# A change to a kernel

A Trainium2 kernel in raw Bass. Each change is traced through the code before it is run; then its result is given, and at the end why.

## The inputs

From the reference program:

~~~python
kernel_name = 'mk_seq_preln_d1_jaxref_r4_23bb2a'
~~~

The reference program's inputs, by name, type and shape:

~~~text
L0_attn_x: float32 [8, 512, 256]
L0_attn_Wq: float32 [256, 256]
L0_attn_bq: float32 [256]
L0_attn_Wk: float32 [256, 256]
L0_attn_bk: float32 [256]
L0_attn_Wv: float32 [256, 256]
L0_attn_bv: float32 [256]
L0_attn_Wo: float32 [256, 256]
L0_attn_bo: float32 [256]
L0_ffn_router_w: float32 [256, 8]
L0_ffn_router_b: float32 [8]
L0_ffn_w_c_fc: float32 [8, 256, 1024]
L0_ffn_b_c_fc: float32 [8, 1, 1024]
L0_ffn_w_gate: float32 [8, 256, 1024]
L0_ffn_b_gate: float32 [8, 1, 1024]
L0_ffn_w_c_proj: float32 [8, 1024, 256]
L0_ffn_b_c_proj: float32 [8, 1, 256]
~~~

## The kernel

This version passes the check below. Parts that the changes do not touch are left out, as marked.

~~~python
import concourse.bass as bass
from concourse import mybir
from contextlib import ExitStack
import numpy as np
F32 = mybir.dt.float32
F32R = mybir.dt.float32r
BF16 = mybir.dt.bfloat16
I32 = mybir.dt.int32
ALU = mybir.AluOpType
ACT = mybir.ActivationFunctionType
AXX = mybir.AxisListType.X
P = 128
BATCH, T, C = 8, 512, 256
TT = T // P
# ... lines 15 to 70 left out
        return self.nc.alloc_sbuf_tensor_at(name, shape, dt, offset=offset, align_bytes=4)[:]
def set_apart(nc, ctx, name, size):
    place = nc.sbuf_base, nc.sbuf_base + size
    ctx.enter_context(nc.sbuf_tensor(name, [P, size // 4], F32))
    assert nc.sbuf_base == place[1]
    return place
def attention_phase(nc, d, rt, block, outer):
    ctx = ExitStack()
    with ctx:
        def sb(name, shape, dt=F32):
            return ctx.enter_context(nc.sbuf_tensor(name, shape, dt))
        def sem(name):
            rt[name] = outer.enter_context(nc.semaphore(name))
            return rt[name]
        early, late, kept = (Region(nc, rt[name]) for name in ("early", "late", "kept"))
        rope_table = early.take("rope_table", [P, 2 * T])
        cos, sin = rope_table[:, COS:COS + T], rope_table[:, SIN:SIN + T]
        consts = kept.take("consts_sb", [P, NCONST - 2 * T])
        ident = consts[:, IDENT - 2 * T:IDENT - 2 * T + P]
        rank = consts[:, RANK - 2 * T:RANK - 2 * T + E]
        rt["ident"] = ident
        rt["index"] = consts[:, INDEX - 2 * T:INDEX - 2 * T + 1]
        ident_bf = sb("ident_bf", [P, P], BF16)
        causal_bf = sb("causal_bf", [P, P], BF16)
        later_bf = sb("later_bf", [P, P], BF16)
        tri_bf = kept.take("tri_bf", [P, P], BF16)
        ones_bf = kept.take("ones_bf", [P, P], BF16)
        zeros = early.take("zeros", [P, NSLOT * C // P // FILLS])
        wq = [early.take(f"wq_{part}", [P, CK, C], F32R) for part in ("hi", "lo")]
        wk = [early.take(f"wk_{part}", [P, CK, C], F32R) for part in ("hi", "lo")]
        wv = [early.take(f"wv_{part}", [P, CK, C], F32R) for part in ("hi", "lo")]
        wr = kept.take("wr", [P, CK, 32])
        bqk = sb("bqk", [P, 4])
        bv_all = sb("bv_all", [P, C])
        bo_all = kept.take("bo_all", [P, C])
        rb_all = kept.take("rb_all", [P, E])
        attn = late.take("attn", [P, TT, C])
        attnT = late.take("attnT", [P, CK, T])
        xr = late.take("xr", [P, TT, C])
        pv_sb = late.take("pv_sb", [P, T])
        wo = late.take("wo", [P, CK, C])
        hT = late.take("hT", [P, CK, T])
        x1 = late.take("x1", [P, TT, C])
        raw_q, raw_k = (late.take(f"raw_{side}", [P, CK, C]) for side in "qk")
        raw_v = Region(nc, (late.at, late.end)).take("raw_v", [P, CK, C])
        hn = Region(nc, (late.at - 4 * CK * C * 2, late.end)).take("hn", [P, 2, TT, C])
        x_in = early.take("x_in", [P, TT, C])
        stats1 = sb("stats1", [P, TT, 6])
        mv1 = sb("mv1", [P, TT, 2])
        rs1 = sb("rs1", [P, 3, TT])
        xn = early.take("xn", [P, TT, C])
        xnT = [early.take(f"xnT_{part}", [P, CK, T], F32R) for part in ("hi", "lo")]
        qk_b = early.take("qk_b", [P, 2, T])
        rope_c = early.take("rope_c", [P, 2, T])
        rope_s = early.take("rope_s", [P, 2, T])
        hilo = early.take("hilo", [P, 4, 2, T], F32R)
        v_sb = sb("v_sb", [P, 2, TT, HEADS, DH + 1])
        qst = sb("qst", [ROWS, NG, GH, T], F32R)
        kst = sb("kst", [ROWS, NG, GH, T], F32R)
        mx = sb("mx", [P, 2, GH, TT])
        negmax = sb("negmax", [TT * GH, 2, P], F32R)
        probs = sb("probs", [P, 2, GH, T])
        rden = kept.take("rden", [P, TT, GH])
        stats2 = kept.take("stats2", [P, TT, 6])
        mv2 = kept.take("mv2", [P, TT, 2])
        rs2 = kept.take("rs2", [P, 3, TT])
        lgT = kept.take("lgT", [P, P])
        logits = kept.take("logits", [P, TT, E])
        top = kept.take("top", [P, 2, TT])
        picked = kept.take("picked", [P, 2, TT])
        eq = kept.take("eq", [P, TT, E])
        onehot = kept.take("onehot", [P, TT, K, E])
        onehot_bf = kept.take("onehot_bf", [P, TT, K, E], BF16)
        posm = kept.take("posm", [P, TT, K, E])
        pos = kept.take("pos", [P, TT, K])
        over = kept.take("over", [P, TT, K])
        slot_f = kept.take("slot_f", [P, TT, K])
        base = kept.take("base", [P, 1])
        put_at = kept.take("put_at", [P, 2, TT * K], I32)
        dlt = kept.take("dlt", [P, TT])
# ... lines 151 to 156 stand in the diff
        w_high = sem("w_high")
        ld_x, ld_xr, st_x1 = sem("ld_x"), sem("ld_xr"), sem("st_x1")
        st_hilo = [sem(f"st_hilo{c}") for c in range(CK)]
        ld_stack = [sem(f"ld_stack{g}") for g in range(NG)]
        ld_max = sem("ld_max")
        st_zero = sem("st_zero")
        st_tok = rt["st_tok"] = [sem(f"st_tok{i}") for i in range(2)]
        made, z_ready = sem("made"), sem("z_ready")
        ld_ones, wr_set = sem("ld_ones"), sem("wr_set")
        p1_done, p2_done, pv_done = sem("p1_done"), sem("p2_done"), sem("pv_done")
        maxT_done, atT_done = sem("maxT_done"), sem("atT_done")
        xT_done, qk_done, v_done = sem("xT_done"), sem("qk_done"), sem("v_done")
        oT_done, o_done, hT_done = sem("oT_done"), sem("o_done"), sem("hT_done")
        lt_done, lg_done, pf_done = sem("lt_done"), sem("lg_done"), sem("pf_done")
        exp_done, negmax_out, pv_out = sem("exp_done"), sem("negmax_out"), sem("pv_out")
        xl_out, w_split = sem("xl_out"), sem("w_split")
        xT_out, qk_out, oT_out, hT_out = sem("xT_out"), sem("qk_out"), sem("oT_out"), sem("hT_out")
        lt_out, ex_done = sem("lt_out"), sem("ex_done")
        red_done, at_out, v_out = sem("red_done"), sem("at_out"), sem("v_out")
        o_out, lg_out, pf_out = sem("o_out"), sem("lg_out"), sem("pf_out")
        mv1_done, mv2_done, xn_done, h_done = sem("mv1_done"), sem("mv2_done"), sem("xn_done"), sem("h_done")
        sin_done, rope_done, oh_done, dlt_done, put_done = (sem("sin_done"), sem("rope_done"), sem("oh_done"),
                                                            sem("dlt_done"), sem("put_done"))
        rs1_done, rs2_done = sem("rs1_done"), sem("rs2_done")
        cos_done, hilo_done, xr_done = sem("cos_done"), sem("hilo_done"), sem("xr_done")
        dve_step, newton1, newton2 = sem("dve_step"), sem("newton1"), sem("newton2")
        hilo_half = sem("hilo_half")
        st_first, ld_first = ([sem(f"{name}{i}") for i in range(2)] for name in ("st_first", "ld_first"))
        sp_passed, dve_passed, pool_passed = sem("sp_passed"), sem("dve_passed"), sem("pool_passed")
        PIECES = {
            (0, 0): ("M", 0), (0, 1): ("H", 0), (0, 2): ("H", 1), (0, 3): ("A", 0), (0, 4): ("L", 0), (0, 5): ("R", 0),
            (0, 6): ("X", 0), (0, 7): ("X", 1),
            (1, 1): ("Q", 0), (1, 2): ("M", 0), (1, 3): ("A", 0), (1, 4): ("Q", 1), (1, 5): ("F", 0),
            (1, 6): ("Q", 2),
            (2, 1): ("Q", 3), (2, 2): ("M", 0), (2, 3): ("A", 0), (2, 4): ("V", 0), (2, 5): ("T", 0),
            (2, 6): ("T", 1),
            (3, 0): ("M", 0), (3, 1): ("O", 0), (3, 2): ("O", 1), (3, 3): ("A", 0),
            (3, 5): ("V", 1),
        }
        M_AT = tuple(next(u for gg, u in PIECES if gg == g and PIECES[gg, u][0] == "M") for g in range(NG))
        V_AT = ((2, 4), (3, 5))
        Q_AT = ((1, 1), (1, 4), (1, 6), (2, 1))
        FIRST = [at for at in sorted(PIECES) if PIECES[at][0] in "XQV"]
        def bank_of(b, g, u):
            if isinstance(b, int) and b == -1:
                return ps[:, FIRST.index((g, u)), :]
            return pvb if isinstance(b, int) and (b, g, u) in SECOND_BANK else misc
        def piece_there(b, g, kind):
            s = 4 * b + g
            return {
                "M": there(s, 1, 32) if isinstance(b, int) else True,
                "A": there(s, 3, 34) if isinstance(b, int) else True,
                "X": there(b, -1, 6), "Q": there(b, -1, 6), "V": there(b, -1, 6),
                "T": there(b, 1, 8), "O": there(b, 1, 8),
                "H": there(b, 2, 9), "L": there(b, 2, 9), "R": there(b, 2, 9), "F": there(b, 2, 9),
            }[kind]
        def freed(b, g, kind, n):
            return {
                "M": (negmax_out, 4 * b + g),
                "A": (at_out, 4 * b + g - 2),
                "X": (xl_out, 2 * b + 2 + n + 1),
                "Q": (qk_out, 4 * b + 4 + n + 1),
                "V": (v_out, 2 * b + 2 + n + 1),
                "T": (oT_out, 2 * b - 2 + n + 1),
                "O": (o_out, 2 * b - 2 + n + 1),
                "H": (hT_out, 2 * (b - 2) + n + 1),
                "L": (lt_out, b - 2 + 1),
                "R": (lg_out, b - 2 + 1),
                "F": (pf_out, b - 2 + 1),
            }[kind]
        def last_piece(b, g, u):
            if isinstance(b, int) and (b == -1 or (b, g, u) in SECOND_BANK):
                return None
            keys = sorted(PIECES)
            at = keys.index((g, u))
            for back in range(1, 2 * len(keys)):
                k = at - back
                bb = b if k >= 0 else b - 1
                gg, uu = keys[k % len(keys)]
                kind, n = PIECES[gg, uu]
# ... lines 237 to 248 left out
        def in_pairs(bank):
            return ps[:, bank, :].rearrange("p (h k) -> p h k", h=2)
        def scores1(u, width):
            if u >= PAIRED:
                return [ps[:, bank, 0:width] for bank in banks1(u)]
# ... lines 254 to 261 left out
        def load_first_stack(eng, n, pair):
            eng.wait_ge(st_first[n], 16)
            heads = slice(2 * pair * T, 2 * (pair + 1) * T)
            for i in range(2):
                q = rt["qk"][0, 0, :, 0:GH * DH, :].rearrange("c (d h) t -> d c (h t)", h=GH)[:, :, heads]
                k = rt["qk"][0, 1, i, 0:GH * DH, :].rearrange("(d c h) t -> d c (h t)", h=GH, c=1)[:, :, heads]\
                    .to_broadcast([DH, 2, 2 * T])
# ... lines 269 to 271 left out
        def _(sp):
# ... lines 273 to 276 left out
                wait(sp, hilo_done, 4 * b + n + 1)
                dst = rt["qk"][b, n % 2, :, bass.ts(n // 2, P), :]
                sp.dma_start(dst.rearrange("h p t -> p h t"), hilo[:, n].bitcast(F32)).then_inc(st_hilo[n // 2], 16)
            def store_first(n, part):
                wait(sp, hilo_done, n + 1)
                side = slice(GH * DH * part, GH * DH * (part + 1))
                dst = rt["qk"][0, n, :, side, :].rearrange("h p t -> p h t")
                sp.dma_start(dst, hilo[side, n].bitcast(F32)).then_inc(st_hilo[0] if part else st_first[n], 16)
            def load_stack(b, g):
                wait_apart(sp, st_hilo[g // 2], 32 * (b + 1), sp_passed)
                wait_apart(sp, p2_done, TILES2 * (4 * b + g - 3), sp_passed)
                group = bass.ts(g, GH * DH)
                for i in range(2):
                    q = rt["qk"][b, 0, :, group, :].rearrange("c (d h) t -> d c (h t)", h=GH)
                    k = rt["qk"][b, 1, i, group, :].rearrange("(d c h) t -> d c (h t)", h=GH, c=1)\
                        .to_broadcast([DH, 2, GH * T])
                    for stack, src in ((qst, q), (kst, k)):
                        rows = stack[2 * DH * i:2 * DH * (i + 1), g].rearrange("r h t -> r (h t)").bitcast(F32)
                        sp.dma_start(rows, src).then_inc(ld_stack[g], 16)
            def send_max(b, g):
                s = 4 * b + g
                wait(sp, negmax_out, s)
                wait(sp, p2_done, TILES2 * (s - 4))
                sp.dma_start(qst[MROW:MROW + 1, (g - 1) % 4].rearrange("r h t -> r (h t)").bitcast(F32),
                             negmax[:, (g - 1) % 2, :].bitcast(F32))\
                    .then_inc(ld_max, 16)
            def body_slot(b, g, u):
                if isinstance(b, int) and (b, g, u) in FIRST_LOAD_AT:
                    rt["load_first_weights"](sp, FIRST_LOAD_AT.index((b, g, u)))
                if u == 0 and g == 0 and there(b, 1, 6):
                    load_x(b + 1)
                if u == 0 and g < 3 and there(b, 1, 7):
                    load_stack(b, g + 1)
                if u == 0 and g == 3 and there(b, 0, 6):
                    load_stack(b + 1, 0)
                if u == M_AT[g] + 1 and piece_there(b, g, "M"):
                    send_max(b, g)
                if (g, u) == ((0, 3) if b > 2 else (1, 4)) and there(b, 1, 8):
                    wait(sp, o_out, 2 * (b - 1))
                    sp.dma_start(xr[:], d["x"][bass.ts(b - 1, T), :].rearrange("(t p) c -> p t c", p=P))\
                        .then_inc(ld_xr, 16)
                if (g, u) in ((1, 7), (2, 2), (2, 4), (3, 1)) and there(b, 0, 6):
                    store_hilo(b + 1, ((1, 7), (2, 2), (2, 4), (3, 1)).index((g, u)))
                if (g, u) == (3, 4) and there(b, 1, 8):
                    wait(sp, o_out, 2 * b)
                    sp.dma_start(rt["x1"][bass.ts(b - 1, T), :].rearrange("(t p) c -> p t c", p=P), x1[:])\
                        .then_inc(st_x1, 16)
            def body(b):
                for g, u in before_late(b):
                    body_slot(b, g, u)
            load_x(0)
            sp.dma_start(consts[:], d["consts"][:, 2 * T:]).then_inc(ld_const, 16)
            for i, (w_sb, name) in enumerate(((raw_q, "wqT"), (raw_k, "wkT"), (raw_v, "wvT"))):
                if i == 2:
                    sp.dma_start(rope_table, d["consts"][:, 0:2 * T]).then_inc(ld_w, 16)
                sp.dma_start(w_sb[:], d[name].rearrange("(k p) n -> p k n", p=P)).then_inc(ld_proj[i], 16)
            sp.dma_start(wo[:], d["woT"].rearrange("(k p) n -> p k n", p=P)).then_inc(ld_w, 16)
            load_x(1)
            store_first(0, 0)
            store_first(1, 0)
            for pair in range(2):
                load_first_stack(sp, 1, pair)
            store_first(0, 1)
            store_first(1, 1)
            for n in range(2, 4):
                store_hilo(0, n)
            for g in range(1, NG):
                load_stack(0, g)
            body(0)
            body(1)
            for b in range(2, 7):
                body(b)
            body(7)
            body(8)
            rt["late_slot"]["sp"] = body_slot
        @block.tensor
        def _(pe):
            mm = nc.tensor.matmul
            def free_banks(s, u, second):
                wait(pe, red_done, 8 * s + u - 1 if there(s, 0, 31) else 8 * 32)
# ... lines 357 to 362 stand in the diff
                    mm(in_pairs(banks1(u)[0])[:, :, bass.ts(i, P)], ident_bf[:],
                       causal_bf[:].unsqueeze(1).to_broadcast([P, 2, P]), start=True, stop=False, skip_group_check=True)
                    return
                for bank in banks1(u):
                    mm(ps[:, bank, bass.ts(i, P)], ident_bf[:], causal_bf[:], start=True, stop=False, skip_group_check=True)
            def mask2(u):
                j = u // 2
                at = P * j - min(P * j, T - 2 * P)
                if u >= PAIRED:
                    mm(in_pairs(banks2(u)[0])[:, :, at:at + P], ident_bf[:], later_bf[:].unsqueeze(1).to_broadcast([P, 2, P]),
                       start=True, stop=False, skip_group_check=True)
                    return
                for bank in banks2(u):
                    mm(ps[:, bank, at:at + P], ident_bf[:], later_bf[:], start=True, stop=False, skip_group_check=True)
            def pass1(b, g, u):
                i, pr = u // 2, u % 2
                if u < 2 and g == 0 and isinstance(b, int) and b == 0:
                    pe.wait_ge(ld_first[u], 64)
                elif u == 0:
                    wait(pe, ld_stack[g], 64 * (b + 1) if g else 64 * b)
                width = max(2 * P, P * (i + 1))
                for hh, bank in enumerate(scores1(u, width)):
                    h = 2 * pr + hh
                    last = mm(bank, qst[0:MROW, g, h, bass.ts(i, P)], kst[0:MROW, g, h, 0:width],
                              start=False, stop=True, skip_group_check=True)
                last.then_inc(p1_done, 1)
            def pass2(t, g, u):
                j, pr = u // 2, u % 2
                if u == 0:
                    wait(pe, ld_max, 16 * (t + 1))
                q0 = min(P * j, T - 2 * P)
                if u >= PAIRED:
                    for hh in range(2):
                        last = mm(in_pairs(banks2(u)[0])[:, hh, :], kst[0:ROWS, g, 2 * pr + hh, bass.ts(j, P)], qst[0:ROWS, g, 2 * pr + hh, q0:T],
                                  start=False, stop=True, skip_group_check=True)
                    last.then_inc(p2_done, 1)
                    return
                for hh in range(2):
                    h = 2 * pr + hh
                    mm(ps[:, banks2(u)[hh], 0:T - q0], kst[0:ROWS, g, h, bass.ts(j, P)], qst[0:ROWS, g, h, q0:T],
                       start=False, stop=True, skip_group_check=True).then_inc(p2_done, 1)
            def pv(t, bt, g, j):
                wait(pe, exp_done, tiles2(t, 2 * j + 1, 1))
                if j == 0:
                    wait(pe, pv_out, t)
                    if g == 0:
                        wait(pe, v_out, 2 * (bt + 1))
                for h in range(GH):
                    last = mm(pvb[32 * h:32 * h + DH + 1, P * j:T], v_sb[:, bt % 2, j, GH * g + h, :], probs[:, j % 2, h, P * j:T],
                              start=(j == 0), stop=(j == TT - 1))
                last.then_inc(pv_done, 1)
            def turn(dst, src_of, n):
                for k in range(n):
                    last = nc.tensor.transpose(dst[:, bass.ts(k, P)], src_of(k), ident)
                return last
            def piece(b, g, u):
                kind, n = PIECES[g, u]
                if not piece_there(b, g, kind):
                    return
                s, misc = 4 * b + g, bank_of(b, g, u)
                free = last_piece(b, g, u)
                if free:
                    wait(pe, *free)
                if kind == "M":
                    wait(pe, red_done, 8 * s)
                    nc.tensor.transpose(misc[0:TT * GH, 0:P], mx[:, (g - 1) % 2].rearrange("p h i -> p (h i)"), ident)\
                        .then_inc(maxT_done, 1)
                elif kind == "A":
                    wait(pe, pv_out, s - 2)
                    turn(misc, lambda k: pv_sb[:, bass.ts(k, P)], TT).then_inc(atT_done, 1)
                elif kind == "X":
                    wait(pe, xn_done, b + 2)
                    turn(misc, lambda k: xn[:, k, bass.ts(n, P)], TT).then_inc(xT_done, 1)
                elif kind == "Q":
                    wait(pe, xl_out, 2 * (b + 2))
                    product3(nc, misc, [([w[:, c, bass.ts(n // 2, P)] for w in (wq, wk)[n % 2]], [x[:, c, :] for x in xnT])
                                   for c in range(CK)]).then_inc(qk_done, 1)
                elif kind == "V":
                    for k in range(2):
                        last = product3(nc, misc[:, bass.ts(k, C)],
                                       [([x[:, c, bass.ts(2 * n + k, P)] for x in xnT], [w[:, c, :] for w in wv])
                                        for c in range(CK)])
                    last.then_inc(v_done, 1)
                elif kind == "T":
                    wait(pe, at_out, 4 * b)
                    turn(misc, lambda k: attn[:, k, bass.ts(n, P)], TT).then_inc(oT_done, 1)
                elif kind == "O":
                    wait(pe, oT_out, 2 * b)
                    for k in range(2):
                        for c in range(CK):
                            last = mm(misc[:, bass.ts(k, C)], attnT[:, c, bass.ts(2 * n + k, P)], wo[:, c, :],
                                      start=(c == 0), stop=(c == CK - 1))
                    last.then_inc(o_done, 1)
                elif kind == "H":
                    wait(pe, h_done, b - 1)
                    turn(misc, lambda k: hn[:, b % 2, k, bass.ts(n, P)], TT).then_inc(hT_done, 1)
                elif kind == "L":
                    wait(pe, hT_out, 2 * (b - 1))
                    for c in range(CK):
                        for k in range(TT):
                            last = mm(misc[32 * k:32 * k + 32, 0:P], wr[:, c, :], hT[:, c, bass.ts(k, P)],
                                      start=(c == 0), stop=(c == CK - 1))
                    last.then_inc(lt_done, 1)
                elif kind == "R":
                    wait(pe, lt_out, b - 1)
                    turn(misc, lambda k: lgT[:], 1).then_inc(lg_done, 1)
                elif kind == "F":
                    wait(pe, oh_done, b - 1)
                    out = misc[:, 0:TT * K * E].rearrange("p (t k e) -> p t k e", t=TT, k=K)
                    flat = misc[:, 0:TT * K * E]
                    mm(flat, tri_bf[:], onehot_bf[:].rearrange("p t k e -> p (t k e)"), start=True, stop=False)
                    for j in range(TT - 1):
                        mm(out[:, j + 1:TT].rearrange("p t k e -> p t (k e)"), ones_bf[:],
                           onehot_bf[:, j].rearrange("p k e -> p (k e)")
                           .rearrange("p (a n) -> p a n", a=1).to_broadcast([P, TT - 1 - j, K * E]),
                           start=False, stop=False)
                    for j in range(TT):
                        last = mm(out[:, :, 1, :], ones_bf[:],
                                  onehot_bf[:, j, 0:1, :].to_broadcast([P, TT, E]), start=False, stop=(j == TT - 1))
                    last.then_inc(pf_done, 1)
            def body(b):
                for g in range(4):
                    s = 4 * b + g
                    for u in range(SLOTS):
                        if (g, u) not in before_late(b):
                            continue
                        first, second = there(b, 0, 7), not isinstance(b, int) or 0 <= s - 2 <= 31
                        free_banks(s, u, second)
                        if second and u < PAIRED:
                            mask2(u)
                        if first:
                            mask1(u)
                        if second and u >= PAIRED:
# ... lines 496 to 501 stand in the diff
                            pv(s - 2, b - (g < 2), (g - 2) % 4, (u - 3) // 2)
                        if u == 1 and (not isinstance(b, int) or 0 <= s - 3 <= 31):
                            pv(s - 3, b - (g < 3), (g - 3) % 4, 3)
                        if (g, u) in PIECES:
                            piece(b, g, u)
            pe.wait_ge(ld_const, 16)
            for g, u in FIRST:
                if PIECES[g, u][0] != "X":
                    pe.wait_ge(w_split, {("Q", 0): 1, ("Q", 1): 2, ("Q", 2): 1, ("Q", 3): 2}.get(PIECES[g, u], 3))
                piece(-1, g, u)
# ... lines 512 to 517 stand in the diff
            for b in range(2, 7):
                body(b)
            body(7)
            body(8)
            rt["late_slot"]["pe"] = piece
        @block.scalar
        def _(act):
            A = nc.scalar.activation
            def exps(t, u):
                j, pr = u // 2, u % 2
                q0 = min(P * j, T - 2 * P)
                if u >= PAIRED:
                    wait(act, p2_done, tiles2(t, u, 0))
                    if pr == 0:
                        wait(act, pv_done, 4 * t + j - 1)
                    A(probs[:, j % 2, 2 * pr:2 * pr + 2, P * j:T],
                      in_pairs(banks2(u)[0])[:, :, P * j - q0:T - q0], ACT.Exp,
                      scale=float(DH) ** -0.5).then_inc(exp_done, 1)
                    return
                for hh in range(2):
                    wait(act, p2_done, tiles2(t, u, hh))
                    if pr == 0 and hh == 0:
                        wait(act, pv_done, 4 * t + j - 1)
                    A(probs[:, j % 2, 2 * pr + hh, P * j:T], ps[:, banks2(u)[hh], P * j - q0:T - q0], ACT.Exp,
                      scale=float(DH) ** -0.5).then_inc(exp_done, 1)
            def max_out(b, g):
                s = 4 * b + g
                wait(act, maxT_done, s)
                wait(act, p2_done, TILES2 * (s - 3) + 1)
                A(negmax[:, (g - 1) % 2, :], misc[0:TT * GH, 0:P], ACT.Copy, scale=-1.0).then_inc(negmax_out, 1)
            def body_slot(b, g, u):
                s = 4 * b + g
                if u == M_AT[g] + 1 and piece_there(b, g, "M"):
                    max_out(b, g)
                if u == 2 and (not isinstance(b, int) or 0 <= s - 3 <= 31):
                    wait(act, pv_done, 4 * (s - 2))
                    wait(act, atT_done, s - 3)
                    A(pv_sb[:], pvb, ACT.Copy).then_inc(pv_out, 1)
                if (g, u) in ((0, 7), (1, 0)) and piece_there(b, g, "X"):
                    n = g
                    wait(act, xT_done, 2 * b + 2 + n + 1)
                    wait(act, v_done, 2 * (b + 1))
                    A(xnT[0][:, n, :], bank_of(b, 0, 6 + n), ACT.Copy).then_inc(xT_out, 1)
                if (g, u - 1) in Q_AT and piece_there(b, g, "Q"):
                    n = Q_AT.index((g, u - 1))
                    wait(act, qk_done, 4 * b + 4 + n + 1)
                    wait(act, cos_done, 4 * b + 4 + n - 1)
                    wait(act, sin_done, 4 * b + 4 + n - 1)
                    part = 2 * (n % 2) + n // 2
                    A(qk_b[:, n % 2, :], bank_of(b, g, u - 1), ACT.Identity, bias=bqk[:, part:part + 1])\
                        .then_inc(qk_out, 1)
                if (g, u) in ((2, 6), (2, 7)) and piece_there(b, g, "T"):
                    n = u - 6
                    wait(act, oT_done, 2 * b - 2 + n + 1)
                    wait(act, o_done, 2 * (b - 1))
                    A(attnT[:, n, :], bank_of(b, g, 5 + n), ACT.Copy).then_inc(oT_out, 1)
                if (g, u) in ((0, 2), (0, 3)) and there(b, 2, 9):
                    n = u - 2
                    wait(act, hT_done, 2 * (b - 2) + n + 1)
                    A(hT[:, n, :], bank_of(b, g, 1 + n), ACT.Copy).then_inc(hT_out, 1)
                if (g, u) == (0, 5) and there(b, 2, 9):
                    wait(act, lt_done, b - 1)
                    A(lgT[:], misc[:, 0:P], ACT.Copy).then_inc(lt_out, 1)
                if (g, u) == (1, 4) and there(b, 2, 9):
                    wait(act, dlt_done, b - 1)
                    A(ex[:], dlt[:], ACT.Exp).then_inc(ex_done, 1)
                if not isinstance(b, int) or 0 <= s - 2 <= 31:
                    exps(s - 2, u)
            def body(b):
                for g, u in before_late(b):
                    body_slot(b, g, u)
            for n in range(CK):
                act.dma_start(bqk[:, n:n + 1], d["bq"][bass.ts(n, P)].rearrange("(p a) -> p a", a=1)).then_inc(ld_w, 16)
                act.dma_start(bqk[:, 2 + n:3 + n], d["bk"][bass.ts(n, P)].rearrange("(p a) -> p a", a=1))\
                    .then_inc(ld_w, 16)
            for all_rows, name in ((bv_all, "bv"), (bo_all, "bo"), (rb_all, "rb")):
                act.dma_start(all_rows[:], d[name].rearrange("(a n) -> a n", a=1).to_broadcast([P, all_rows.shape[1]]))\
                    .then_inc(ld_w, 16)
            act.wait_ge(wr_set, 1)
            act.dma_start(wr[:, :, 0:E], d["wr"].rearrange("(k p) n -> p k n", p=P)).then_inc(ld_w, 16)
            A(lgT[:, 0:1], wr[:, 0, E:E + 1], ACT.Exp)
# ... lines 599 to 623 left out
        def _(dve):
# ... lines 625 to 660 left out
            def choose(chain, b, k, src):
                chain(V.reduce_max(top[:, k, :], src, AXX))
                chain(V.tensor_tensor(eq[:], src, top[:, k, :].unsqueeze(2).to_broadcast([P, TT, E]), ALU.is_equal))
                chain(V.tensor_tensor(eq[:], eq[:], rank.unsqueeze(1).to_broadcast([P, TT, E]), ALU.mult))
                chain(V.reduce_max(picked[:, k, :], eq[:], AXX))
                chain(V.tensor_tensor(onehot[:, :, k, :], rank.unsqueeze(1).to_broadcast([P, TT, E]),
                                      picked[:, k, :].unsqueeze(2).to_broadcast([P, TT, E]), ALU.is_equal))
            def route(chain, b, part):
                if part == 0:
                    wait(dve, lg_done, b - 1)
                    V.tensor_tensor(logits[:], misc[:, 0:P].rearrange("p (t r) -> p t r", t=TT)[:, :, 0:E],
                                    rb_all[:].unsqueeze(1).to_broadcast([P, TT, E]), ALU.add).then_inc(lg_out, 1)
# ... lines 673 to 705 left out
            def body_slot(chain, b, g, u):
                s = 4 * b + g
                if u == 4 and piece_there(b, g, "A"):
# ... lines 709 to 714 left out
                    V.tensor_tensor(attn[:, :, g3 * GH * DH:(g3 + 1) * GH * DH].rearrange("p t (h r) -> p t h r", h=GH),
                                    at[:, :, :, 0:DH], rden[:].unsqueeze(3).to_broadcast([P, TT, GH, DH]),
                                    ALU.mult).then_inc(at_out, 1)
                if (g, u) in ((0, 7), (1, 0)) and there(b, -1, 6):
# ... lines 719 to 721 left out
                    V.tensor_tensor(xnT[1][:, n, :], bank_of(b, 0, 6 + n), xnT[0][:, n, :].bitcast(F32), ALU.subtract)\
                        .then_inc(xl_out, 1)
                if (g, u - 1) in V_AT and there(b, -1, 6):
# ... lines 725 to 727 left out
                    V.tensor_tensor(v_sb[:, (b + 1) % 2, 2 * n:2 * n + 2, :, 0:DH],
                                    bank_of(b, g, u - 1).rearrange("p (k h r) -> p k h r", k=2, h=HEADS),
                                    bv_all[:].rearrange("p (a h r) -> p a h r", a=1, h=HEADS).to_broadcast([P, 2, HEADS, DH]),
                                    ALU.add).then_inc(v_out, 1)
# ... lines 732 to 742 left out
                if there(b, 0, 7):
# ... lines 744 to 747 left out
                    both = ps[:, banks1(u)[0]:banks1(u)[0] + 2, :] if u >= PAIRED else in_pairs(banks1(u)[0])
# ... lines 749 to 813 left out
            V.tensor_copy(ident_bf[:], ident).then_inc(made, 1)
# ... lines 815 to 842 left out
        def _(pool):
# ... lines 844 to 861 left out
            def body_slot(b, g, u):
# ... lines 863 to 892 left out
                if (g, u) == ((0, 7) if b > 2 else (2, 1)) and there(b, 1, 8):
                    wait(pool, ld_xr, 16 * b)
                    G.tensor_tensor(xr[:], xr[:], bo_all[:].unsqueeze(1).to_broadcast([P, TT, C]), ALU.add)\
# ... lines 896 to 919 left out
            pool.dma_start(kst[ZROW:ROWS].rearrange("r g h t -> r (g h t)"),
                          d["rows"][1:2].bitcast(F32R).to_broadcast([2, NG * GH * T])).then_inc(ld_ones, 16)
# ... lines 922 to 952 left out
def first_weights(nc, d, rt, outer):
# ... lines 954 to 958 left out
    w0 = rt["w0"] = [[region.take(f"w{kind}0_{part}", [P, 2 * HID], F32R) for kind in "fgp"] for part in ("hi", "lo")]
# ... lines 960 to 966 left out
    def load_first_weights(sp, part):
        if part == 0:
            sp.wait_ge(rt["xn_done"], BATCH)
            sp.wait_ge(rt["v_done"], 2 * BATCH)
            sp.wait_ge(rt["v_out"], 2 * BATCH)
# ... lines 972 to 988 left out
    rt.update(load_weights=load_weights, load_first_weights=load_first_weights,
              split_first_hi=split_first_hi, split_first_lo=split_first_lo)
# ... lines 991 to 1001 left out
def expert_phase(nc, d, rt, block):
# ... lines 1003 to 1006 left out
    NT = tuple(-(-w // P) for _, w in BLK)
# ... lines 1008 to 1012 left out
    with ctx:
        def sb(name, shape, dt=F32):
            return ctx.enter_context(nc.sbuf_tensor(name, shape, dt))
        def sem(name):
            return ctx.enter_context(nc.semaphore(name))
        ident, raw = rt["ident"], rt["raw"]
        region = Region(nc, rt["late"])
        late_g, late_p = ([region.take(f"w{kind}1_{part}", [P, 2 * HID], F32R) for part in ("hi", "lo")] for kind in "gp")
# ... lines 1021 to 1031 left out
        ps = rt["ps"]
# ... lines 1033 to 1065 left out
        def picked_out(b, t):
            return ps[:, TT * (b - PICKED) + t, 0:C]
# ... lines 1068 to 1078 left out
        got_row = [[sem(f"got_row{b}_{i}") for i in range(TT)] for b in range(FINE, PICKED)]
# ... lines 1080 to 1126 left out
        def _(sp):
# ... lines 1128 to 1135 left out
            def load_bias(e, epar):
                sp.dma_start(b_proj[:, epar, :], d["bp"][e].to_broadcast([P, C])).then_inc(ld_bp[epar], 16)
# ... lines 1138 to 1142 left out
            def body(half, par):
                e = 2 * half + par
                for n in range(3):
# ... lines 1146 to 1165 left out
                    if isinstance(e, int) and (e, n) == (LAST, 0):
# ... lines 1167 to 1170 left out
                        sp.dma_start(wanted, rt["high"].rearrange("q n -> (q n)").rearrange("(a n) -> a n", a=1).to_broadcast([P, 2 * T]))                            .then_inc(ld_wanted, 16)
# ... lines 1172 to 1187 left out
        def _(pe):
            mm = nc.tensor.matmul
            def turn(e, half, epar, n, c):
# ... lines 1191 to 1197 left out
                for k, size in tiles(n):
                    last = nc.tensor.transpose(ps[:, TURN + c, P * k:P * k + size], rows[0:size, par, k, bass.ts(c, P)],
                                               ident[0:size, 0:size])
                last.then_inc(turned, 1)
            def up(e, n, par, hc):
# ... lines 1203 to 1208 left out
                for kind, bank, free, done in ((0, FC, fc_out, fc_done), (1, GATE, gated_done, gate_done)):
# ... lines 1210 to 1212 left out
                    product3(nc, ps[:, bank + hc % 2, 0:width],
                            [([w_[:, c, bass.ts(hc, P)] for w_ in w], [x[:, sd, c, 0:width] for x in (xh, xl)])
                             for c in range(CK)]).then_inc(done, 1)
            def project(e, n, par):
# ... lines 1217 to 1221 left out
                for k, size in tiles(n):
# ... lines 1223 to 1230 left out
                    if at_end and k == 0:
                        for hc in range(HK):
                            pe.wait_ge(al_done, 8 * (3 * e + n) + hc + 1)
                            for i, (a_, w_) in enumerate(((0, wh), (0, wl), (1, wh))):
                                last = mm(ps[0:size, PROJ + q % 2, 0:C], a[hc][a_], w_[:, hc, :],
# ... lines 1236 to 1238 left out
                    product3(nc, ps[0:size, PROJ + q % 2, 0:C],
# ... lines 1240 to 1265 left out
            for at in range(TT):
                for i, (b, k) in enumerate(PICKS):
                    if b == PICKED:
                        last = mm(picked_out(b, at), select[:, i, bass.ts(at, P)], o_sb[:, (TB[2] + k) % OB, :],
                                  start=(k == tiles_of(b)[0]), stop=(k == tiles_of(b)[-1]))
                last.then_inc(pick_done, 1)
            for i, (b, k) in enumerate(PICKS):
# ... lines 1273 to 1276 left out
                for at in range(TT):
                    last = mm(picked_out(b, at), select[0:size, i, bass.ts(at, P)], o_sb[0:size, (TB[2] + k) % OB, :],
# ... lines 1279 to 1281 left out
        def split_in(eng, e, n, par, c, high):
            k = 2 * (3 * e + n) + c
            width = BLK[n][1]
            src = ps[:, TURN + c, 0:width]
# ... lines 1286 to 1293 left out
        def _(act):
# ... lines 1295 to 1320 left out
            def body(half, par):
                e = 2 * half + par
                for n in range(3):
                    width = BLK[n][1]
                    for hc in range(HK):
# ... lines 1326 to 1333 left out
                        A(fc[:, hc % 2, 0:width], ps[:, FC + hc % 2, 0:width], ACT.Identity,
# ... lines 1335 to 1352 left out
        def _(dve):
# ... lines 1354 to 1434 left out
            def tiles_out(e, half, n, par):
                if n == 0:
                    dve.wait_ge(ld_bp[par], 16 * half + 16)
                for k, size in tiles(n):
# ... lines 1439 to 1444 left out
                    V.tensor_tensor(o_sb[0:size, q % OB, :], ps[0:size, PROJ + q % 2, 0:C], b_proj[0:size, par, :],
                                    ALU.add).then_inc(tile_out, 1)
            def body(half, par):
                e = 2 * half + par
                for n in range(3):
                    width = BLK[n][1]
                    for hc in range(HK):
# ... lines 1452 to 1456 left out
                        V.scalar_tensor_tensor(gated[:, hc % 2, 0:width], ps[:, GATE + hc % 2, 0:width],
# ... lines 1458 to 1490 left out
        def _(pool):
# ... lines 1492 to 1587 left out
def build(nc, d):
    ctx = ExitStack()
    with ctx:
        def dram(name, shape):
            return nc.dram_tensor(name, shape, F32, kind="Internal").ap()
        rt = {
# ... lines 1594 to 1598 left out
            "slot": ctx.enter_context(nc.sbuf_tensor("slot_all", [P, BATCH * TT * K], I32)),
            "prob": ctx.enter_context(nc.sbuf_tensor("prob_all", [P, BATCH * TT * K], F32)),
# ... lines 1601 to 1603 left out
            "ps": ctx.enter_context(nc.psum_tensor("ps", [P, 8, T], F32)),
            "rows": ctx.enter_context(nc.sbuf_tensor("rows", [P, 2, 4, C], F32)),
            "b_fc": ctx.enter_context(nc.sbuf_tensor("b_fc", [P, E, HK], F32)),
            "b_gate": ctx.enter_context(nc.sbuf_tensor("b_gate", [P, E, HK], F32)),
# ... lines 1608 to 1643 left out
~~~

## The check

Each version is built for the chip and then run in the instruction-level simulator with its race detector on. The run must end, and the outputs must be finite and agree with the reference within bounds. A version can fail by a data race, a semaphore race, a deadlock, NaN or inf, wrong values, a read of memory that it has not written, or a refusal by the build. The simulator fills memory that was never written with NaN and refuses most reads of bytes that still belong to an earlier tile.

## Change 1, to the kernel above

~~~diff
--- before.py
+++ after.py
@@ -151,6 +151,9 @@
         ex = kept.take("ex", [P, TT])
         ps = rt["ps"]
         pvb = ps[:, 6, :]
+        FILL_FIRST, FILL_SLOT = 28, 2
+        def in_quarters(bank):
+            return bank.rearrange("p (k t) -> p k t", k=TT)
         misc = ps[:, 7, :]
         ld_const, ld_w = sem("ld_const"), sem("ld_w")
         ld_proj = [sem(f"ld_proj{i}") for i in range(3)]
@@ -357,6 +360,9 @@
                 if second:
                     t = s - 2
                     wait(pe, exp_done, tiles2(t, u - 2, 1) if u >= 2 else tiles2(t - 1, u + 6, 1))
+            def fill_in():
+                mm(in_quarters(pvb), ident_bf[:], ident_bf[:].unsqueeze(1).to_broadcast([P, TT, P]), start=True, stop=True,
+                   skip_group_check=True)
             def mask1(u):
                 i = u // 2
                 if u < PAIRED:
@@ -496,6 +502,9 @@
                             mask2(u)
                         if first:
                             pass1(b, g, u)
+                        if isinstance(b, int) and b == 0 and g < 2:
+                            for _ in range(FILL_SLOT):
+                                fill_in()
                         if second:
                             pass2(s - 2, (g - 2) % 4, u)
                         if u in (3, 5, 7) and (not isinstance(b, int) or 0 <= s - 2 <= 31):
@@ -512,6 +521,8 @@
             pe.wait_ge(ld_w, 16 * 10)
             pe.wait_ge(made, 5)
             pe.wait_ge(ld_ones, 32)
+            for _ in range(FILL_FIRST):
+                fill_in()
             pe.wait_ge(qk_out, 4)
             body(0)
             body(1)
~~~

### Trace

1. The diff, hunk by hunk.
 - Hunk 1 adds `FILL_FIRST, FILL_SLOT = 28, 2` and `in_quarters`, which views a bank as [128, 4, 128].
 - Hunk 2 adds `fill_in()`, a matmul of `ident_bf` against `ident_bf` broadcast four times. It writes all 512 columns of `pvb`, which is `ps[:, 6, :]`, with `start=True, stop=True` and no semaphore.
 - Hunk 3 issues two `fill_in()` per slot in body(0) for g = 0 and 1, between `pass1` and `pass2`.
 - Hunk 4 issues 28 `fill_in()` after `pe.wait_ge(ld_ones, 32)` and before `pe.wait_ge(qk_out, 4)`.

2. Is the operand legal? Stationary is [128,128] bf16, moving is [128,4,128] = 512 columns, output is 512 fp32 = 2048 bytes, exactly one bank. The Trainium skill's PSUM page sets the limit at one 2 KiB bank per matmul output, so this fits. `ident_bf` is [P, P]; `unsqueeze(1).to_broadcast` is the form `mask1` already uses. The shape is legal.

3. Is `ident_bf` written before the first fill? `V.tensor_copy(ident_bf[:], ident).then_inc(made, 1)` writes it, and `pe.wait_ge(made, 5)` stands ahead of the 28 fills. The other increments of `made` are left out; a threshold of 5 fits the five bf16 constants `ident_bf`, `causal_bf`, `later_bf`, `tri_bf`, `ones_bf`. The source operand is covered on that reading.

4. Who owns bank 6 when the fills begin? `bank_of` returns `ps[:, FIRST.index((g, u)), :]` for b = -1. `FIRST` holds the sorted X, Q, V keys: (0,6) X0 bank 0, (0,7) X1 bank 1, (1,1) Q0 bank 2, (1,4) Q1 bank 3, (1,6) Q2 bank 4, (2,1) Q3 bank 5, (2,4) V0 bank 6, (3,5) V1 bank 7. So V0 of batch 0 is produced in bank 6, over both halves `misc[:, bass.ts(k, C)]`, k = 0, 1. That is all 512 columns, the bytes `fill_in` overwrites.

5. Who reads V0, and when? VectorE, by `V.tensor_tensor(v_sb[:, (b + 1) % 2, 2 * n:2 * n + 2, ...], bank_of(b, g, u - 1)..., ALU.add).then_inc(v_out, 1)`. With b = -1, n = 0 it reads bank 6 and raises `v_out` to 1.

6. Does a wait on TensorE's queue hold the fills until `v_out` reaches 1? After `piece(-1, 3, 5)` the printed lines are `ld_w` 160, `made` 5, `ld_ones` 32, then the fills. `ld_w` and `ld_ones` count input DMAs. `made` counts the constants; the lines placing its increments among VectorE's first pieces are left out, and nothing printed puts the V0 read ahead of them. The waits inside V1's piece are no help either: `last_piece` returns None for b == -1, and kind V itself waits for nothing. `w_split` 3 concerns weights.

7. Could `qk_out` 4 protect it? It follows the 28 fills, and ScalarE raises it on evacuating Q0..Q3 from banks 2 to 5. It says nothing of bank 6.

8. What ordered bank 6 before the change? Its next printed TensorE writer was `pv`, whose g == 0, j == 0 case runs `wait(pe, v_out, 2 * (bt + 1))`: value 2 for batch 0, met before the first write at s = 2, u = 3. The fills move the first rewrite ahead of that wait.

9. By machine order: V0 matmuls, V1 matmuls, three waits, then a fill that starts on bank 6. VectorE is released by `v_done` 1 after V0 and may be reading, or not yet started. The skill's PSUM page says two engines on one bank and quadrant at once collide, and no arbitration happens. If the fill lands first, `v_sb` receives identity columns plus bias.

10. Body(0): at s = 0 and 1 the first of the 2 × 16 = 32 fills repeat the hazard, still with no `v_out` wait before them. `pv` starts at s = 2, so fills do not cut through an open pv group; TensorE's matmuls complete in program order. Whether `SECOND_BANK` holds any b = 0 slot is left out.

11. Is a hang added? `fill_in` waits and increments nothing, so no semaphore count moves. No cycle arises.

12. Weighing: the unordered pair is TensorE's fill writes against VectorE's V0 read of bank 6. A race detector should meet it at the first fills, before wrong `v_sb` values reach an output. The remaining doubt is the unprinted placement of `made`. The forecast is a data race on PSUM bank 6.

Verdict before the run: it fails with a data race (chance of passing: 12 in 100).

### Result

The version failed with a data race.

~~~text
PsumBankConflict: PSUM bank conflict (core 0): DVE READ(ps) and the earlier PE WRITE(ps) both use PSUM bank 6, partitions 0-31, and nothing orders them: the earlier instruction is PE instruction #81 and engine DVE is only synchronized with PE instructions through #44.
Prior Instruction I-618 :  PE Matmult out=[dt.float32@ps_set+3072:[[4096, 128], [1, 512]]] in=[dt.bfloat16@ident_bf_set:[[128, 128], [0, 4], [1, 128]], dt.bfloat16@ident_bf_set:[[128, 128], [1, 128]]] start_tensor_calc=True stop_tensor_calc=True tile_size=(128, 128) tile_position=(0, 0) 
Current Instruction I-6368 : DVE TensorTensor wait:S[v_done]>=1 out=[dt.float32@v_sb_set:[[2176, 128], [17, 32], [1, 16]]] in=[dt.float32@ps_set+3072:[[4096, 128], [1, 512]], dt.float32@bv_all_set:[[256, 128], [0, 2], [1, 256]]] op=AluOpType.add  update:S[v_out]++1
~~~

## Trying a fix

Steps 4 to 9 found this: PE #81 is the first `fill_in()` write, and I-6368 is DVE's V0 read of bank 6, which raises `v_out`. The repair needs TensorE to wait for `v_out` 1 before any fill, which also covers step 10's fills in body(0).

~~~diff
--- before.py
+++ after.py
@@ -522,4 +522,5 @@
             pe.wait_ge(made, 5)
             pe.wait_ge(ld_ones, 32)
+            pe.wait_ge(v_out, 1)
             for _ in range(FILL_FIRST):
                 fill_in()
~~~

All fills now follow VectorE's V0 read. The wait should close no cycle: the message shows that read synchronized with TensorE only through #44, before V1 and every fill. VectorE's later increment of `v_out` follows the counted one, so the semaphore is safe. The remaining risk is a slot of batch 0 in the left-out `SECOND_BANK`, whose piece in `pvb` a later fill could overwrite. A pass is likely. Chance of passing: 86 in 100.

The patched version passed the check.

The pass confirms that `v_out` 1 orders every fill and closes no cycle; the patched version was not run on a chip. The patch cures the fault, giving up any fill issued before V0's read. "PE #81 is the first `fill_in()` write" is likely false: with six matmuls per `product3` (its body is left out), V1 ends at #56, the first fill is #57 and #81 is the 25th.

## Why change 1 failed

The Trainium skill's PSUM page gives the rule: a TensorE write against a VectorE read of one bank and quadrant is not arbitrated. Before the change, `pv` with g == 0 waited for `v_out` 2 before it rewrote bank 6. The 28 fills are issued ahead of that wait, and nothing before them orders them after VectorE's read of V0. A chip is exposed too: the collision raises `PSUM_COLLISION` and spoils the read, and a fill landing first leaves identity values in `v_sb` (not run).

The trace in hindsight. The forecast was right. Steps 4 to 6 decided it, and step 8 names what protected the old code. Steps 3 and 6 rested partly on left-out lines for the increments of `made`. For step 6 the message settles the doubt, since it says that nothing orders the pair. For step 3 the patched version shows only that `ident_bf` is safe behind the `made` wait and the wait for `v_out` 1 together. Step 10 named fills in body(0) as a second exposure without weighing the `ld_first` wait in `pass1` that precedes them. Whether they raced by themselves is not shown, as part of the chain behind that wait is left out; the patched version keeps them behind `v_out` 1. Step 10 also left `SECOND_BANK` open. The message says nothing of it, and the patched version passed with the body(0) fills still in `pvb`.

To carry over. When filler matmuls are added to a PSUM bank, list every earlier tenant of that bank, prologue included, and check that the first fill is ordered after its last reader, by a wait on that reader's semaphore or by another chain of waits.
